# A change to a kernel

A Trainium2 kernel in raw Bass. Each change is traced through the code before it is run; then its result is given, and at the end why.

## The inputs

From the reference program:

~~~python
kernel_name = 'mk_gps_d1_gnn_r8_dd3b99'
~~~

The reference program's inputs, by name, type and shape:

~~~text
x: float32 [2500, 256]
src: int32 [42500]
dst: int32 [42500]
L0_gnn_W0: float32 [512, 256]
L0_gnn_b0: float32 [256]
L0_gnn_W1: float32 [512, 256]
L0_gnn_b1: float32 [256]
L0_gnn_W2: float32 [512, 256]
L0_gnn_b2: float32 [256]
L0_gnn_Wf: float32 [1024, 256]
L0_gnn_bf: float32 [256]
L0_mix_Wqkv: float32 [256, 768]
L0_mix_Wout: float32 [256, 256]
L0_mix_gamma: float32 [256]
L0_ffn_U_i: float32 [256, 256]
L0_ffn_V_i: float32 [256, 256]
L0_ffn_b_i: float32 [256]
L0_ffn_U_f: float32 [256, 256]
L0_ffn_V_f: float32 [256, 256]
L0_ffn_b_f: float32 [256]
L0_ffn_U_c: float32 [256, 256]
L0_ffn_V_c: float32 [256, 256]
L0_ffn_b_c: float32 [256]
L0_ffn_U_o: float32 [256, 256]
L0_ffn_V_o: float32 [256, 256]
L0_ffn_b_o: float32 [256]
~~~

## The kernel

This version passes the check below. Parts that the changes do not touch are left out, as marked.

~~~python
import concourse.bass as bass
from concourse import mybir
from contextlib import ExitStack
F32 = mybir.dt.float32
FP16 = mybir.dt.float16
I32 = mybir.dt.int32
U32 = mybir.dt.uint32
ALU = mybir.AluOpType
ACT = mybir.ActivationFunctionType
AX = mybir.AxisListType
ds = bass.ds
def graph_layer_kernel(nc, x, src, dst, W0, b0, W1, b1, W2, b2, Wf, bf, Wqkv, Wout, gamma,
                       U_i, V_i, b_i, U_f, V_f, b_f, U_c, V_c, b_c, U_o, V_o, b_o, out):
    P = nc.NUM_PARTITIONS
    N, D = x.shape
    E = src.shape[0]
    KH = D // P
    NT = -(-N // P)
    NP = NT * P
    LAST = N - (NT - 1) * P
    HEADS, DH = 8, 32
    SCALE = DH ** -0.5
    EPS = 1e-5
    LAYERS = 3
    G, GR = 4, 32
    UG, SU = 6, 3
    BG = UG * SU
    NG = BG * (-(-N // (BG * G)))
    NU = NG // UG
    ND = NG * G
    US = NT * G
    ET = -(-E // P)
    EL = E - (ET - 1) * P
    ER = (E - P) // GR + 2
    EB = -(-ER // P)
    NGP = -(-NG // 64) * 64
    HG = NGP // 2
    CW = 512
    CHUNKS = [(c, min(CW, ND - c)) for c in range(0, ND, CW)]
    CH, L, UN = 32, 80, 8
    USED = -(-N // L)
    WARM = 3
    SKIP = UN
    TOL = 2.0 ** -15
    GW = KH * CH
    assert CH * L == NP and (NT - 2) % 3 == 0
    y_dram = nc.dram_tensor("y_dram", (NP, 2 * D), FP16, kind="Internal").ap()
    ctx = ExitStack()
    with ctx:
        def sb(name, shape, dt):
            return ctx.enter_context(nc.sbuf_tensor(name, shape, dt))
        def sem(name):
            return ctx.enter_context(nc.semaphore(name))
        ps = [ctx.enter_context(nc.psum_tensor(f"bank{i}", [P, 512], F32)) for i in range(8)]
        X = sb("X", [P, NT, D], F32)
        hT = sb("hT", [P, KH, NP], F32)
        AT = sb("AT", [P, NT, ND], FP16)
        Yp = sb("Yp", [P, NT, 2, D], FP16)
# ... lines 59 to 61 left out
        Wcat = sb("Wcat", [P, 2, KH, 2 * D], F32)
        Wd = sb("Wd", [P, 2, KH, D], F32)
        tmp = sb("tmp", [P, KH, CW], F32)
# ... lines 65 to 71 left out
        rstd = sb("rstd", [P, NT], F32)
# ... lines 73 to 84 left out
        scale = sb("scale", [P, LAYERS, 2], I32)
        scale_f = scale[:, :, :].bitcast(F32)
# ... lines 87 to 89 left out
        yp32 = Yp[:, :, :, :].rearrange("p a b c -> p (a b c)").bitcast(F32)
        cut = [0]
        def early(n):
            cut[0] += n
            return at32[:, cut[0] - n:cut[0]]
        wqkv = early(KH * 3 * D).rearrange("p (k n) -> p k n", k=KH)
        wout = early(KH * D).rearrange("p (k n) -> p k n", k=KH)
        gam = early(D)
        bfb = early(D)
        kmax = early(D)
        kmaxb = early(D)
        kshift = early(2 * D).rearrange("p (b n) -> p b n", b=2)
        kexp = early(2 * D).rearrange("p (b n) -> p b n", b=2)
        kraw = early(NT * D).rearrange("p (t n) -> p t n", t=NT)
# ... lines 104 to 108 left out
        ctxw = early(KH * D).rearrange("p (k n) -> p k n", k=KH)
        qs = early(2 * D).rearrange("p (b n) -> p b n", b=2)
        qn = early(2 * D).rearrange("p (b n) -> p b n", b=2)
        qT = early(2 * D).rearrange("p (b k n) -> p b k n", b=2, k=KH)
        qmx = early(2 * 3 * HEADS).rearrange("p (b s h) -> p b s h", b=2, s=3)
        xn = early(2 * D).rearrange("p (b n) -> p b n", b=2)
        att = kraw
        cut2 = [0]
        def build(n32):
            cut2[0] += n32
            assert cut2[0] <= ND + ND // 2
            return rz[:, cut2[0] - n32:cut2[0]]
        onehot_u = build(2 * BG * US // 2).bitcast(FP16).rearrange("p (b g n) -> p b g n", b=2, g=BG)
        onehot_a = build(2 * BG * P // 2).bitcast(FP16).rearrange("p (b g n) -> p b g n", b=2, g=BG)
# ... lines 123 to 150 left out
        before = hist[:, :, 0:CH * L].rearrange("p k (c t) -> p k c t", t=L)
# ... lines 152 to 173 left out
        def chunks(ap, o, shift=0):
            return ap.rearrange("p (k c) o -> p k c o", k=KH)[:, :, 1 - shift:CH + 1 - shift, o]
# ... lines 176 to 182 left out
        ctx_den ctx_norm ctx_tr ctx_trc ctxw_done ctxw_copied
        q_done qmax_done qsub_done qexp_done qsum_done qrec_done qn_done qt_done qt_copied
        att_done att_copied att_bn att_stats att_std att_rstd att_n att_scaled att_added bf_added
        raw_set dve_step less_done starts_sum start_ready row_hot edge_fields fields_done
        inside_ready inside_sum counted_all owner_hot pair_ready hot_ready counts_done counts_stored
        cnt_done inv_a inv_done some_done
        wd_done y_done y_hi y_lo cat_added agg_done u_done t1_done t2_done t3_done h_done
        mean2_done norm_ready norm_sum scale_ready
        std2_done rstd2_done x2_bn x2_stat xn2_ready xt2_done xt2_copied
        u_loaded v_loaded gb_loaded g_done g_stored g_rest ident_done v_hi v_lo st_init
        cg_done ci_done co_done gi_done hc_done c_done tc_done new_done h_f32
        old_set h_kept preloaded end_diff end_total end_max end_tr end_flag shift_c noted
        gen_cols gen_hots gen_used y_stored gen_iota_ready graph_flag
        scan_done ht_done y_added out_stored warm_done""".split()
        S = {n: sem(n) for n in names}
# ... lines 198 to 203 left out
        XT = -(-(NT - 1) // (LAYERS + 1))
        ST, FT = 8, 12
        block = ctx.enter_context(nc.Block())
        def col(t):
            return slice(t * P, (t + 1) * P)
        NC = len(CHUNKS)
        def degree_bank(c):
            return ps[(4 + c) % 8]
        def edge_tiles(eng, body):
            body(0, P, True, False)
            with eng.Fori(1, ET - 1) as t:
                body(t, P, False, False)
            body(ET - 1, EL, False, True)
# ... lines 217 to 239 left out
        GB = 3 * KH
        def gate_columns(first, b, q):
            return xg[:, q, ds(first, UN), b, :]
        def gate_sums(b):
            return ps[6 + b % 2][:, 0:CH * UN].rearrange("p (c t) -> p t c", t=UN)
# ... lines 245 to 303 left out
        def _(pool):
# ... lines 305 to 316 left out
            nc.gpsimd.affine_select(out=hm, in_=hm, compare_op=ALU.is_ge, fill=0.0,
                                    base=DH - 1, pattern=[[DH, P // DH], [0, DH]], channel_multiplier=-1) \
                .then_inc(S["iota_ready"], 1)
            nc.gpsimd.iota(iota_i, [[1, NGP]], base=0, channel_multiplier=0).then_inc(S["iota_ready"], 1)
            pool.wait_ge(S["iota_ready"], 6)
            nc.gpsimd.tensor_scalar(begin[:, :], iota_i, float(G), 0.0, ALU.mult, ALU.add) \
                .then_inc(S["iota_ready"], 1)
# ... lines 324 to 327 left out
            nc.gpsimd.tensor_scalar(iota_a[:, :], iota_i[:, 0:P], 1.0, 1.0, ALU.mult, ALU.add) \
                .then_inc(S["iota_ready"], 1)
            pool.wait_ge(S["iota_ready"], 10)
            nc.gpsimd.iota(iota_i[:, 0:EB], [[P, EB]], base=0, channel_multiplier=1).then_inc(S["iota_ready"], 1)
            pool.wait_ge(S["iota_ready"], 11)
            nc.gpsimd.tensor_scalar(row_no[:, :], iota_i[:, 0:EB], 1.0, 0.0, ALU.mult, ALU.add) \
                .then_inc(S["iota_ready"], 1)
            pool.wait_ge(S["kmax_done"], NT + 1)
            nc.gpsimd.partition_all_reduce(kmaxb, kmax, P, bass.bass_isa.ReduceOp.max) \
                .then_inc(S["kmaxb_ready"], 1)
            pool.wait_ge(S["mixvec_loaded"], 32)
            pool.wait_ge(S["xn_ready"], NT)
            for t in range(NT):
                nc.gpsimd.tensor_tensor(X[:, t, :], X[:, t, :], bfb, ALU.add).then_inc(S["bf_added"], 1)
            for t in range(NT):
                pool.wait_ge(S["att_stats"], t + 1)
                nc.gpsimd.tensor_scalar(att[:, t, :], att[:, t, :], stat[:, t, 0:1], None, ALU.subtract) \
                    .then_inc(S["att_n"], 1)
                pool.wait_ge(S["att_n"], 2 * t + 1)
                nc.gpsimd.tensor_tensor(att[:, t, :], att[:, t, :], gam, ALU.mult).then_inc(S["att_n"], 1)
            for t in range(NT):
                pool.wait_ge(S["att_scaled"], t + 1)
                pool.wait_ge(S["bf_added"], t + 1)
                nc.gpsimd.tensor_tensor(X[:, t, :], X[:, t, :], att[:, t, :], ALU.add).then_inc(S["att_added"], 1)
            nc.gpsimd.iota(gen_iota[:, :], [[1, CW]], base=0, channel_multiplier=0) \
                .then_inc(S["gen_iota_ready"], 1)
            pool.wait_ge(S["graph_flag"], 1)
            exact = pool.value_load(flag[0:1, 1:2], min_val=0, max_val=1)
            def load_edges(p, gather):
                def body(t, rows, first, last):
                    n = p * ET + t
                    pool.wait_ge(S["gen_used"], n + 1)
                    if rows == P:
                        s_, d_ = src[ds(t * P, P)], dst[ds(t * P, P)]
                    else:
                        s_, d_ = src[(ET - 1) * P:E], dst[(ET - 1) * P:E]
                    pool.dma_start(gen_src[0:rows, :], s_.bitcast(U32).rearrange("(p o) -> p o", o=1)) \
                        .then_inc(S["gen_edges", p // NC], 16)
                    pool.dma_start(gen_dst[0:rows, :], d_.rearrange("(p o) -> p o", o=1)) \
                        .then_inc(S["gen_edges", p // NC], 16)
                    if gather:
                        pool.wait_ge(S["gen_edges", p // NC], (t + (p % NC * ET + 1)) * 32)
                        pool.sem_inc(S["noted"], 1)
                        nc.gpsimd.indirect_dma_start(
                            out=gen_rows[0:rows, :], out_offset=None, in_=y_dram[:, :],
                            in_offset=bass.IndirectOffsetOnAxis(ap=gen_src[0:rows, 0:1], axis=0)) \
                            .then_inc(S["gen_gathered", p // NC], 16)
                with nc.allow_non_contiguous_dma("edges to partitions"):
                    edge_tiles(pool, body)
            with pool.If(exact < 1):
                for c in range(NC):
                    load_edges(c, False)
                for l in range(LAYERS):
                    pool.wait_ge(S["y_lo"], (l + 1) * NT)
                    pool.dma_start(y_dram.rearrange("(s p) m -> p s m", p=P),
                                   Yp[:, :, :, :].rearrange("p s a m -> p s (a m)")).then_inc(S["y_stored"], 16)
# ... lines 384 to 397 left out
        def _(act):
            def transposed_copies(done, copied, dest):
                for t in range(NT):
                    act.wait_ge(S[done], t + 1)
                    nc.scalar.copy(dest[:, :, col(t)], ps[t % 2][:, 0:D].rearrange("p (k n) -> p k n", k=KH)) \
                        .then_inc(S[copied], 1)
# ... lines 404 to 420 left out
            act.wait_ge(S["ctx_tr"], 1)
            nc.scalar.copy(ctxT, ps[4][:, 0:D].rearrange("p (k n) -> p k n", k=KH)).then_inc(S["ctx_trc"], 1)
            act.wait_ge(S["ctxw_done"], 1)
            nc.scalar.copy(ctxw, ps[5][:, :].rearrange("p (k n) -> p k n", k=KH)).then_inc(S["ctxw_copied"], 1)
            for t in range(NT + 2):
                if t < NT:
# ... lines 427 to 432 left out
                        .then_inc(S["qt_copied"], 1)
                if t >= 2:
                    act.wait_ge(S["att_done"], t - 1)
                    nc.scalar.copy(att[:, t - 2, :], ps[6 + t % 2][:, 0:D]).then_inc(S["att_copied"], 1)
            act.wait_ge(S["att_stats"], NT + 1)
            nc.scalar.activation(rstd[:, :], mean[:, :], ACT.Sqrt).then_inc(S["att_std"], 1)
            def first_parts(l):
                act.wait_ge(S["scale_ready"], l + 1)
                if l == 0:
                    act.wait_ge(S["att_rstd"], 1)
                for t in range(NT):
                    n = l * NT + t
                    if l == 0:
                        act.wait_ge(S["att_n"], 2 * t + 2)
                        nc.scalar.activation(att[:, t, :], att[:, t, :], ACT.Identity, scale=rstd[:, t:t + 1]) \
                            .then_inc(S["att_scaled"], 1)
                    act.wait_ge(S["y_done"], n + 1)
                    nc.scalar.activation(Yp[:, t, 0, :], ps[t % 2][:, 0:D], ACT.Identity,
                                         scale=scale_f[:, l, 0:1]).then_inc(S["y_hi"], 1)
            first_parts(0)
            for n in range(NU):
                act.wait_ge(S["counts_done"], n + 1)
                nc.scalar.copy(AT[:, :, n * UG * G:(n + 1) * UG * G].rearrange("p s (g d) -> p s g d", d=G),
                               ps[n % 4][:, 0:UG * US].rearrange("p (g s d) -> p s g d", g=UG, s=NT)) \
                    .then_inc(S["counts_stored"], 1)
            for l in range(LAYERS):
                if l:
                    first_parts(l)
                for c, (c0, w) in enumerate(CHUNKS):
                    for k in range(KH):
                        n = (l * len(CHUNKS) + c) * KH + k
                        act.wait_ge(S["t3_done"], n + 1)
                        act.wait_ge(S["u_done"], l * len(CHUNKS) + c + 1)
                        nc.scalar.activation(hT[:, k, c0:min(c0 + w, NP)], tmp[:, k, 0:min(w, NP - c0)],
                                             ACT.Relu).then_inc(S["h_done"], 1)
            act.wait_ge(S["mean2_done"], 1)
            nc.scalar.activation(rstd[:, :], mean[:, :], ACT.Sqrt).then_inc(S["std2_done"], 1)
            act.wait_ge(S["gb_loaded"], 48)
            for t in range(NT):
# ... lines 472 to 476 left out
            def store_gates(m, first, b):
                act.wait_ge(S["g_done"], m + 1)
                nc.scalar.activation(gate_columns(first, b, 0), gate_sums(b), ACT.Identity,
                                     bias=gcol[:, b // KH, b % KH:b % KH + 1]).then_inc(S["g_stored"], 1)
# ... lines 481 to 496 left out
            def steps(r, first, end, full):
                lo, hi = first // UN, end // UN
                if not full:
                    with act.Fori(lo, hi - 1) as j:
                        for u in range(UN):
                            body(r, j, u, j * UN + UN)
                    for u in range(UN):
                        body(r, hi - 1, u, 0)
                    return
                with act.Fori(lo, hi) as j:
                    for u in range(UN):
                        body(r, j, u)
            rounds(act, steps, lambda r, look: None)
        @block.vector
        def _(dve):
# ... lines 512 to 518 left out
            def norm_stats(data, ready, done, stats):
                for t in range(NT):
                    ready(t)
                    if t >= 2:
                        dve.wait_ge(S[stats], t - 1)
                    nc.vector.bn_stats(bn6[:, t % 2, :], data[:, t, :]).then_inc(S[done], 1)
                    dve.wait_ge(S[done], t + 1)
                    nc.vector.bn_aggr(stat[:, t, :], bn6[:, t % 2, :]).then_inc(S[stats], 1)
                dve.wait_ge(S[stats], NT)
            def x_ready(t):
                if t % XT == 0 and t < NT - 1:
                    dve.wait_ge(S["x_loaded", t // XT], 16)
                if t == NT - 1:
                    dve.wait_ge(S["x_last_loaded"], 16)
# ... lines 533 to 544 left out
            def step(ins):
                done[0] += 1
                ins.then_inc(S["dve_step"], 1)
                dve.wait_ge(S["dve_step"], done[0])
            def rows_below():
                dve.wait_ge(S["edges_loaded"], 96)
                step(nc.vector.tensor_copy(first[:, :], draw[:, :, 0]))
                dve.wait_ge(S["iota_ready"], 12)
                for b in range(EB):
                    nc.vector.tensor_scalar(less[:, b, :], begin[:, :], first[:, b:b + 1], None, ALU.is_gt) \
                        .then_inc(S["less_done"], 1)
            def source_fields():
                nc.vector.tensor_scalar(f_i, sraw, log_p, log_g, ALU.arith_shift_right, ALU.arith_shift_left) \
                    .then_inc(S["edge_fields"], 1)
                nc.vector.tensor_scalar(f_j, draw, G - 1, None, ALU.bitwise_and).then_inc(S["edge_fields"], 1)
                dve.wait_ge(S["edge_fields"], 2)
                nc.vector.tensor_tensor(f_i, f_i, f_j, ALU.bitwise_or).then_inc(S["edge_fields"], 1)
                dve.wait_ge(S["edge_fields"], 3)
                nc.vector.tensor_copy(edge_u, f_i).then_inc(S["edge_fields"], 1)
            def other_fields():
                nc.vector.tensor_scalar(sraw, sraw, P - 1, None, ALU.bitwise_and).then_inc(S["edge_fields"], 1)
                nc.vector.tensor_scalar(draw, draw, log_g, None, ALU.arith_shift_right).then_inc(S["edge_fields"], 1)
                dve.wait_ge(S["edge_fields"], 6)
                nc.vector.tensor_copy(edge_a, sraw).then_inc(S["edge_fields"], 1)
                nc.vector.tensor_copy(edge_g, draw).then_inc(S["edge_fields"], 1)
            def start_rows():
                dve.wait_ge(S["starts_sum"], 1)
                for h in range(2):
                    nc.vector.tensor_scalar(start[:, h * HG:(h + 1) * HG], ps[h][:, 0:HG], -1.0, 0.0,
                                            ALU.add, ALU.max).then_inc(S["start_ready"], 1)
                dve.wait_ge(S["start_ready"], 2)
                for b in range(EB):
                    nc.vector.tensor_scalar(less[:, b, :], start[:, :], row_no[:, b:b + 1], None, ALU.is_equal) \
                        .then_inc(S["row_hot"], 1)
# ... lines 579 to 608 left out
                nc.vector.tensor_tensor(d_, d_, lower, ALU.subtract).then_inc(S["wd_done"], 1)
# ... lines 610 to 680 left out
            def heads(ap):
                return ap.rearrange("p (h c) -> p h c", c=DH)
            def spread(ap):
                return ap.unsqueeze(2).to_broadcast([P, HEADS, DH])
            for t in range(NT + 3):
# ... lines 686 to 703 left out
                if t >= 3:
                    dve.wait_ge(S["att_copied"], t - 2)
                    if t >= 5:
                        dve.wait_ge(S["att_stats"], t - 4)
                    nc.vector.bn_stats(bn6[:, b, :], att[:, t - 3, :]).then_inc(S["att_bn"], 1)
                if was:
                    dve.wait_ge(S["qrec_done"], t)
# ... lines 711 to 719 left out
            dve.wait_ge(S["att_std"], 1)
            nc.vector.reciprocal(rstd[:, :], rstd[:, :]).then_inc(S["att_rstd"], 1)
            def second_part(l, t):
                n = l * NT + t
                if l < LAYERS:
                    dve.wait_ge(S["y_hi"], n + 1)
                    nc.vector.scalar_tensor_tensor(out=Yp[:, t, 1, :], in0=ps[t % 2][:, 0:D],
                                                   scalar=scale_f[:, l, 0:1], in1=Yp[:, t, 0, :],
                                                   op0=ALU.mult, op1=ALU.subtract).then_inc(S["y_lo"], 1)
                else:
                    dve.wait_ge(S["y_done"], n + 1)
                dve.wait_ge(S["att_added"], t + 1 if l == 0 else NT)
                if l > 0:
                    dve.wait_ge(S["cat_added"], n + 1 - NT)
                nc.vector.tensor_tensor(X[:, t, :], X[:, t, :], ps[t % 2][:, D:2 * D], ALU.add) \
                    .then_inc(S["cat_added"], 1)
                if l == LAYERS:
                    dve.wait_ge(S["cat_added"], n + 1)
                    if t >= 2:
                        dve.wait_ge(S["x2_stat"], t - 1)
                    nc.vector.bn_stats(bn6[:, t % 2, :], X[:, t, :]).then_inc(S["x2_bn"], 1)
                    dve.wait_ge(S["x2_bn"], t + 1)
                    nc.vector.bn_aggr(stat[:, t, :], bn6[:, t % 2, :]).then_inc(S["x2_stat"], 1)
            for t in range(NT):
                second_part(0, t)
            def halves(ap, count):
                return ap.rearrange("p (n o) -> p n o", o=2).unsqueeze(1).to_broadcast([P, BG, count, 2])
            dve.wait_ge(S["pair_ready"], 4)
            for n in range(NG // BG):
                if n >= 2:
                    dve.wait_ge(S["counts_done"], (n - 1) * SU)
                g_ = slice(n * BG, (n + 1) * BG)
                for hot, iota, pair, w in ((onehot_u, iota_u, pair_u, US), (onehot_a, iota_a, pair_a, P)):
                    nc.vector.tensor_tensor(hot[:, n % 2].rearrange("p g (n o) -> p g n o", o=2),
                                            halves(iota[:, :], w // 2),
                                            pair[:, g_, :].unsqueeze(2).to_broadcast([P, BG, w // 2, 2]),
                                            ALU.is_equal).then_inc(S["hot_ready"], 1)
            dve.wait_ge(S["counts_done"], NU - SU)
            for d in range(G):
                nc.vector.tensor_scalar(owner_hot[d], owner[:, 0:NG], float(d + 1), None, ALU.is_equal) \
                    .then_inc(S["owner_hot"], 1)
            def bounds(c, n, by_place=False):
                c0, w = CHUNKS[c]
                dve.wait_ge(S["cnt_done"], n)
                count, above, any_ = degree_bank(c)[:, 0:w], inv[:, c0:c0 + w], some[:, c0:c0 + w]
                if by_place:
                    count = count.rearrange("p (d g) -> p g d", d=G)
                    above, any_ = (ap.rearrange("p (g d) -> p g d", d=G) for ap in (above, any_))
                nc.vector.tensor_scalar(above, count, 1.0, None, ALU.max).then_inc(S["inv_a"], 1)
                nc.vector.tensor_scalar(any_, count, 1.0, None, ALU.min).then_inc(S["some_done"], 1)
            def inverse(c):
                c0, w = CHUNKS[c]
                nc.vector.reciprocal(inv[:, c0:c0 + w], inv[:, c0:c0 + w]).then_inc(S["inv_done"], 1)
            dve.wait_ge(S["counts_done"], NU)
            for c in range(NC):
                bounds(c, NC, True)
            dve.wait_ge(S["inv_a"], NC)
            def hot_rows(p):
                c0, w = CHUNKS[p % NC]
                def body(t, rows, first, last):
                    n = p * ET + t
                    dve.wait_ge(S["gen_edges", p // NC], (t + (p % NC * ET + 1)) * 32)
                    nc.vector.tensor_scalar(gen_col[0:rows, :], gen_dst[0:rows, :], -float(c0), None, ALU.add) \
                        .then_inc(S["gen_cols"], 1)
                    dve.wait_ge(S["gen_cols"], n + 1)
                    nc.vector.tensor_scalar(gen_hot[0:rows, 0:w], gen_iota[0:rows, 0:w], gen_col[0:rows, 0:1],
                                            None, ALU.is_equal).then_inc(S["gen_hots"], 1)
                edge_tiles(dve, body)
            for l in range(LAYERS + 1):
# ... lines 789 to 793 left out
                if l == 0:
                    dve.wait_ge(S["graph_flag"], 1)
                    exact = dve.value_load(flag[0:1, 1:2], min_val=0, max_val=1)
                    with dve.If(exact < 1):
                        dve.wait_ge(S["gen_iota_ready"], 1)
                        for c in range(NC):
                            hot_rows(c)
                            bounds(c, NC + c + 1)
                        dve.wait_ge(S["inv_a"], 2 * NC)
                        dve.nop()
                    dve.nop()
                    inverse(0)
                    inverse(1)
                for c, (c0, w) in enumerate(CHUNKS):
                    m = l * len(CHUNKS) + c
                    with dve.If(exact < 1):
                        hot_rows(NC + m)
                        dve.nop()
                    dve.wait_ge(S["agg_done"], m + 1)
                    if l == 0:
                        dve.wait_ge(S["inv_done"], c + 1)
                    if c:
                        dve.wait_ge(S["h_done"], m * KH)
                    else:
                        dve.wait_ge(S["y_lo"], (l + 1) * NT)
                    for k in range(KH):
                        nc.vector.scalar_tensor_tensor(
                            out=tmp[:, k, 0:w], in0=ps[(2 if c % 2 == 0 else 6) + k][:, 0:w],
                            scalar=scale_f[:, l, 1:2], in1=inv[:, c0:c0 + w], op0=ALU.mult, op1=ALU.mult) \
                            .then_inc(S["t1_done"], 1)
                    dve.wait_ge(S["u_done"], m + 1)
                    for k in range(KH):
                        dve.wait_ge(S["t1_done"], m * KH + k + 1)
                        nc.vector.tensor_tensor(tmp[:, k, 0:w], tmp[:, k, 0:w], ps[4 + k][:, 0:w],
                                                ALU.add).then_inc(S["t2_done"], 1)
                    for k in range(KH):
                        dve.wait_ge(S["t2_done"], m * KH + k + 1)
                        nc.vector.scalar_tensor_tensor(out=tmp[:, k, 0:w], in0=tmp[:, k, 0:w],
                                                       scalar=bcol[:, l, k:k + 1], in1=some[:, c0:c0 + w],
                                                       op0=ALU.add, op1=ALU.mult).then_inc(S["t3_done"], 1)
                    if l == 0 and c + 2 < NC:
                        inverse(c + 2)
# ... lines 836 to 841 left out
            dve.wait_ge(S["std2_done"], 1)
            nc.vector.reciprocal(rstd[:, :], rstd[:, :]).then_inc(S["rstd2_done"], 1)
            dve.wait_ge(S["rstd2_done"], 1)
            def normalized(t):
                if t >= 2:
                    dve.wait_ge(S["xt2_done"], t - 1)
                nc.vector.tensor_scalar(xn2[:, t % 2], X[:, t, :], stat[:, t, 0:1], rstd[:, t:t + 1],
                                        ALU.subtract, ALU.mult).then_inc(S["xn2_ready"], 1)
# ... lines 850 to 854 left out
            def gate_rests(m, first, b):
                dve.wait_ge(S["g_stored"], m + 1)
                nc.vector.scalar_tensor_tensor(out=gate_columns(first, b, 1), in0=gate_sums(b),
                                               scalar=gcol[:, b // KH, b % KH:b % KH + 1],
                                               in1=gate_columns(first, b, 0), op0=ALU.add, op1=ALU.subtract) \
                    .then_inc(S["g_rest"], 1)
# ... lines 861 to 870 left out
            def kc(ap):
                return ap.rearrange("p (k c) -> p k c", k=KH)
            def body(r, j, u, full, gates_of=None):
# ... lines 874 to 886 left out
                                             0.0, ALU.mult, ALU.add).then_inc(S["c_done"], 1)
                if gates_of is not None and 1 <= u <= GB:
                    gate_rests(j * GB + (u - 1), gates_of, u - 1)
                if full:
                    m = (r - 1) * L + j * UN
                    nc.vector.tensor_scalar(old_h, kept, -1.0, None, ALU.mult).then_inc(S["old_set"], 1)
                    dve.wait_ge(S["old_set"], m + (u + 1))
                    dve.wait_ge(S["tc_done"], n + (u + 1))
                    nc.vector.tensor_tensor_scan(news[:, new], factors_h.rearrange("p n o -> p (n o)"),
                                                 terms_h.rearrange("p n o -> p (n o)"),
                                                 0.0, ALU.mult, ALU.add).then_inc(S["new_done"], 1)
                else:
                    dve.wait_ge(S["tc_done"], n + (u + 1))
                    nc.vector.tensor_tensor(chunks(new_h[new], 1), go, tc, ALU.mult).then_inc(S["new_done"], 1)
                nc.vector.tensor_tensor(h_out, go, tc, ALU.mult).then_inc(S["h_f32"], 1)
# ... lines 902 to 904 left out
            def steps(r, first, end, full):
                lo, hi = first // UN, end // UN
                if not full:
                    with dve.Fori(lo, hi - 1) as j:
                        for u in range(UN):
                            body(r, j, u, False, j * UN + UN)
                    for u in range(UN):
                        body(r, hi - 1, u, False, 0)
                    return
                with dve.Fori(lo, hi) as j:
                    for u in range(UN):
                        body(r, j, u, True)
# ... lines 917 to 946 left out
        def _(pe):
            def transposes(ready, done, copied, src_):
                for t in range(NT):
                    pe.wait_ge(S[ready], t + 1)
                    if t >= 2:
                        pe.wait_ge(S[copied], t - 1)
                    for k in range(KH):
                        ins = nc.tensor.transpose(ps[t % 2][:, col(k)], src_[:, t % 2, col(k)], ident[:, :])
                    ins.then_inc(S[done], 1)
            pe.wait_ge(S["iota_ready"], 10)
            transposes("xn_ready", "xt_done", "xt_copied", xn)
            def node_product(bank, t, w, off=0):
                for k in range(KH):
                    ins = nc.tensor.matmul(bank[:, off:off + w.shape[2]], hT[:, k, col(t)], w[:, k, :],
                                           start=(k == 0), stop=(k == KH - 1))
                return ins
            def sum_norms(l):
                pe.wait_ge(S["norm_ready"], l + 1)
                nc.tensor.matmul(ps[1][:, 0:3], ones_f[:, :], norms[:, :], start=True, stop=True) \
                    .then_inc(S["norm_sum"], 1)
# ... lines 967 to 989 left out
            def q_product(t):
                if t >= 2:
                    pe.wait_ge(S["qsub_done"], t - 1)
                node_product(ps[t % 2], t, wqkv[:, :, 0:D]).then_inc(S["q_done"], 1)
# ... lines 994 to 1034 left out
                    if t >= 4:
                        pe.wait_ge(S["att_copied"], t - 3)
                    for k in range(KH):
                        ins = nc.tensor.matmul(ps[6 + t % 2][:, 0:D], qT[:, t % 2, k, :], ctxw[:, k, :],
                                               start=(k == 0), stop=(k == KH - 1))
                    ins.then_inc(S["att_done"], 1)
            def y_tiles(l):
                if l < LAYERS:
                    pe.wait_ge(S["wcat_loaded", l], 16)
                pe.wait_ge(S["wf_loaded", l], 16)
                if l < LAYERS:
                    pe.wait_ge(S["scale_ready"], l + 1)
                for t in range(NT):
                    n = l * NT + t
                    if l and t * P % CW == 0:
                        pe.wait_ge(S["h_done"], ((l - 1) * NC + t * P // CW + 1) * KH)
                    if n >= 2:
                        pe.wait_ge(S["cat_added"], n - 1)
                    if l < LAYERS:
                        ins = node_product(ps[t % 2], t, Wcat[:, l % 2, :, :])
                    else:
                        ins = node_product(ps[t % 2], t, Wcat[:, l % 2, :, D:2 * D], D)
                    ins.then_inc(S["y_done"], 1)
            pe.wait_ge(S["qsub_done"], NT)
            y_tiles(0)
            def degrees(c):
                c0, w = CHUNKS[c]
                n = w // G
                for d in range(G):
                    ins = nc.tensor.matmul(degree_bank(c)[:, d * n:(d + 1) * n], ones_h[:, :],
                                           owner_hot[d][:, c0 // G:c0 // G + n], start=True, stop=True)
                ins.then_inc(S["cnt_done"], 1)
            def edge_products(p, outs):
                w = CHUNKS[p % NC][1]
                def body(t, rows, first, last):
                    n = p * ET + t
                    pe.wait_ge(S["gen_hots"], n + 1)
                    if p >= NC:
                        pe.wait_ge(S["gen_gathered", p // NC], (t + (p % NC * ET + 1)) * 16)
                    for i, (bank, lhs, begin, end) in enumerate(outs):
                        ins = nc.tensor.matmul(bank[:, 0:w], lhs[0:rows], gen_hot[0:rows, 0:w],
                                               start=first and begin, stop=last and end)
                    ins.then_inc(S["gen_used"], 1)
                edge_tiles(pe, body)
            for n in range(NU):
                if n % SU == 0:
                    pe.wait_ge(S["hot_ready"], 2 * (n // SU + 1))
                if n >= 4:
                    pe.wait_ge(S["counts_stored"], n - 3)
                for i in range(UG):
                    g = n % SU * UG + i
                    ins = nc.tensor.matmul(ps[n % 4][:, i * US:(i + 1) * US], onehot_a[:, n // SU % 2, g, :],
                                           onehot_u[:, n // SU % 2, g, :], start=True, stop=True)
                ins.then_inc(S["counts_done"], 1)
            pe.wait_ge(S["counts_stored"], NU)
            for c in range(NC):
                pe.wait_ge(S["owner_hot"], G)
                degrees(c)
            for l in range(LAYERS + 1):
# ... lines 1094 to 1097 left out
                if l == 0:
                    pe.wait_ge(S["graph_flag"], 1)
                    exact = pe.value_load(flag[0:1, 1:2], min_val=0, max_val=1)
                    with pe.If(exact < 1):
                        pe.sem_inc(S["gen_used"], 1)
                        pe.wait_ge(S["some_done"], NC)
                        for c in range(NC):
                            edge_products(c, [(degree_bank(c), ones_h, True, True)])
                            pe.drain().then_inc(S["cnt_done"], 1)
                        pe.wait_ge(S["some_done"], 2 * NC)
                        pe.drain()
                    pe.nop()
                pe.wait_ge(S["y_lo"], (l + 1) * NT)
                pe.wait_ge(S["wd_done"], l + 1)
                for c, (c0, w) in enumerate(CHUNKS):
                    m = l * len(CHUNKS) + c
# ... lines 1114 to 1116 left out
                    def block_products(s, start, stop):
                        for part in range(2):
                            for k in range(KH):
                                lhs = Yp[:, ds(s, 1), part, col(k)].rearrange("p s n -> p (s n)")
                                rhs = AT[:, ds(s, 1), c0:c0 + w].rearrange("p s n -> p (s n)")
                                ins = nc.tensor.matmul(ps[base + k][:, 0:w], lhs, rhs,
                                                       start=start and part == 0, stop=stop and part == 1)
                        return ins
# ... lines 1125 to 1145 left out
            def transpose(t):
                pe.wait_ge(S["xn2_ready"], t + 1)
                if t >= 2:
                    pe.wait_ge(S["xt2_copied"], t - 1)
                for k in range(KH):
                    ins = nc.tensor.transpose(ps[4 + t % 2][:, col(k)], xn2[:, t % 2, col(k)], ident[:, :])
                ins.then_inc(S["xt2_done"], 1)
            for t in range(NT):
                transpose(t)
            def gate_products(m, first, b):
                if isinstance(m, int) and m < 2:
                    pe.wait_ge(S["xt2_copied"], NT)
                    pe.wait_ge(S["u_loaded"], 48)
                else:
                    pe.wait_ge(S["g_rest"], m - 1)
                for k in range(KH):
                    ins = nc.tensor.matmul(ps[6 + b % 2][:, 0:CH * UN].rearrange("p (c t) -> p c t", t=UN),
                                           Ucat[:, k, col(b)],
                                           hT[:, k, :].rearrange("p (c t) -> p c t", t=L)[:, :, ds(first, UN)],
                                           start=(k == 0), stop=(k == KH - 1))
                ins.then_inc(S["g_done"], 1)
# ... lines 1167 to 1171 left out
            def preload(u, t):
                for g in range(3):
                    for q in range(2):
                        part = xg[:, q, ds(t, 1), g * KH:(g + 1) * KH, :].rearrange("p t b c -> p (t b c)")
                        nc.tensor.matmul(ps[2 * g + u % 2][:, 0:GW], ident_h[:, :], part,
                                         start=q == 0, stop=False, skip_group_check=True)
            def preload_old(u, row, first):
                for b in range(3 * KH):
                    bank, o = ps[b // KH * 2 + u % 2], b % KH * CH
                    for k in range(KH):
                        for w in (Vhi, Vlo):
                            ins = nc.tensor.matmul(bank[:, o:o + CH], w[:, k, col(b)],
                                                   rows_h[:, k, ds(row, 1), first:first + CH]
                                                   .rearrange("p t c -> p (t c)"),
                                                   start=False, stop=False, skip_group_check=True)
                ins.then_inc(S["preloaded"], 1)
# ... lines 1188 to 1190 left out
                def add(b):
                    bank, o = ps[b // KH * 2 + u % 2], b % KH * CH
                    for k in range(KH):
                        ins = nc.tensor.matmul(bank[:, o:o + CH], Vhi[:, k, col(b)],
                                               chunks(new_h[u % 2], 1, shift)[:, k], start=False,
                                               stop=k == KH - 1, skip_group_check=True)
                    return ins
# ... lines 1198 to 1231 left out
            def after(r, look):
                if look is not None:
                    pe.wait_ge(S["end_max"], look)
                    nc.tensor.transpose(ps[6][0:1, 0:P], moved[:, 0:1], ident[:, :]).then_inc(S["end_tr"], 1)
# ... lines 1236 to 1245 left out
_INS = ["x", "src", "dst", "L0_gnn_W0", "L0_gnn_b0", "L0_gnn_W1", "L0_gnn_b1", "L0_gnn_W2", "L0_gnn_b2",
# ... lines 1247 to 1249 left out
def kernel(**inputs):
# ... lines 1251 to 1255 left out
    for name in _INS:
        a = np.ascontiguousarray(inputs[name])
        arrays[f"in_{name}"] = a
        args.append(nc.dram_tensor(f"in_{name}", a.shape, mybir.dt.from_np(a.dtype), kind="ExternalInput").ap())
    out = nc.dram_tensor("out", inputs["x"].shape, F32, kind="ExternalOutput").ap()
# ... lines 1261 to 1264 left out
~~~

## The check

Each version is built for the chip and then run in the instruction-level simulator with its race detector on. The run must end, and the outputs must be finite and agree with the reference within bounds. A version can fail by a data race, a semaphore race, a deadlock, NaN or inf, wrong values, a read of memory that it has not written, or a refusal by the build. The simulator fills memory that was never written with NaN and refuses most reads of bytes that still belong to an earlier tile.

## Change 1, to the kernel above

~~~diff
--- before.py
+++ after.py
@@ -94,7 +94,8 @@
             return at32[:, cut[0] - n:cut[0]]
         wqkv = early(KH * 3 * D).rearrange("p (k n) -> p k n", k=KH)
         wout = early(KH * D).rearrange("p (k n) -> p k n", k=KH)
-        gam = early(D)
+        gam = tmp[:, 1, 0:D]
+        added = tmp[:, 0, :].rearrange("p (b n) -> p b n", b=2)
         bfb = early(D)
         kmax = early(D)
         kmaxb = early(D)
@@ -112,7 +113,7 @@
         qT = early(2 * D).rearrange("p (b k n) -> p b k n", b=2, k=KH)
         qmx = early(2 * 3 * HEADS).rearrange("p (b s h) -> p b s h", b=2, s=3)
         xn = early(2 * D).rearrange("p (b n) -> p b n", b=2)
-        att = kraw
+        att = yp32[:, 0:NT * D].rearrange("p (t n) -> p t n", t=NT)
         cut2 = [0]
         def build(n32):
             cut2[0] += n32
@@ -186,7 +187,7 @@
         raw_set dve_step less_done starts_sum start_ready row_hot edge_fields fields_done
         inside_ready inside_sum counted_all owner_hot pair_ready hot_ready counts_done counts_stored
         cnt_done inv_a inv_done some_done
-        wd_done y_done y_hi y_lo cat_added agg_done u_done t1_done t2_done t3_done h_done
+        wd_done y_done y_hi y_lo cat_copied cat_added agg_done u_done t1_done t2_done t3_done h_done
         mean2_done norm_ready norm_sum scale_ready
         std2_done rstd2_done x2_bn x2_stat xn2_ready xt2_done xt2_copied
         u_loaded v_loaded gb_loaded g_done g_stored g_rest ident_done v_hi v_lo st_init
@@ -207,6 +208,8 @@
         def col(t):
             return slice(t * P, (t + 1) * P)
         NC = len(CHUNKS)
+        def tiles_ahead(n):
+            return [t for t in range(NT) if n % SU == 0 and t * (NU // SU) // NT == n // SU]
         def degree_bank(c):
             return ps[(4 + c) % 8]
         def edge_tiles(eng, body):
@@ -345,10 +348,18 @@
                     .then_inc(S["att_n"], 1)
                 pool.wait_ge(S["att_n"], 2 * t + 1)
                 nc.gpsimd.tensor_tensor(att[:, t, :], att[:, t, :], gam, ALU.mult).then_inc(S["att_n"], 1)
-            for t in range(NT):
+            def add_attention(t):
                 pool.wait_ge(S["att_scaled"], t + 1)
                 pool.wait_ge(S["bf_added"], t + 1)
                 nc.gpsimd.tensor_tensor(X[:, t, :], X[:, t, :], att[:, t, :], ALU.add).then_inc(S["att_added"], 1)
+            add_attention(0)
+            add_attention(1)
+            for t in range(NT):
+                pool.wait_ge(S["cat_copied"], t + 1)
+                pool.wait_ge(S["att_added"], t + 1)
+                nc.gpsimd.tensor_tensor(X[:, t, :], X[:, t, :], added[:, t % 2], ALU.add).then_inc(S["cat_added"], 1)
+                if t + 2 < NT:
+                    add_attention(t + 2)
             nc.gpsimd.iota(gen_iota[:, :], [[1, CW]], base=0, channel_multiplier=0) \
                 .then_inc(S["gen_iota_ready"], 1)
             pool.wait_ge(S["graph_flag"], 1)
@@ -436,25 +447,37 @@
                     nc.scalar.copy(att[:, t - 2, :], ps[6 + t % 2][:, 0:D]).then_inc(S["att_copied"], 1)
             act.wait_ge(S["att_stats"], NT + 1)
             nc.scalar.activation(rstd[:, :], mean[:, :], ACT.Sqrt).then_inc(S["att_std"], 1)
+            def first_part(l, t):
+                n = l * NT + t
+                act.wait_ge(S["y_done"], n + 1)
+                if l == 0:
+                    act.wait_ge(S["att_added"], t + 1)
+                nc.scalar.activation(Yp[:, t, 0, :], ps[t % 2][:, 0:D], ACT.Identity, scale=scale_f[:, l, 0:1]) \
+                    .then_inc(S["y_hi"], 1)
+            def scale_attention(t):
+                act.wait_ge(S["att_n"], 2 * t + 2)
+                nc.scalar.activation(att[:, t, :], att[:, t, :], ACT.Identity, scale=rstd[:, t:t + 1]) \
+                    .then_inc(S["att_scaled"], 1)
+            act.wait_ge(S["scale_ready"], 1)
+            act.wait_ge(S["att_rstd"], 1)
+            scale_attention(0)
+            scale_attention(1)
+            for n in range(NU):
+                for t in tiles_ahead(n):
+                    first_part(0, t)
+                    if t >= 2:
+                        act.wait_ge(S["cat_added"], t - 1)
+                    nc.scalar.copy(added[:, t % 2], ps[t % 2][:, D:2 * D]).then_inc(S["cat_copied"], 1)
+                    if t + 2 < NT:
+                        scale_attention(t + 2)
+                act.wait_ge(S["counts_done"], n + 1)
+                nc.scalar.copy(AT[:, :, n * UG * G:(n + 1) * UG * G].rearrange("p s (g d) -> p s g d", d=G),
+                               ps[2 + n % 4][:, 0:UG * US].rearrange("p (g s d) -> p s g d", g=UG, s=NT)) \
+                    .then_inc(S["counts_stored"], 1)
             def first_parts(l):
                 act.wait_ge(S["scale_ready"], l + 1)
-                if l == 0:
-                    act.wait_ge(S["att_rstd"], 1)
                 for t in range(NT):
-                    n = l * NT + t
-                    if l == 0:
-                        act.wait_ge(S["att_n"], 2 * t + 2)
-                        nc.scalar.activation(att[:, t, :], att[:, t, :], ACT.Identity, scale=rstd[:, t:t + 1]) \
-                            .then_inc(S["att_scaled"], 1)
-                    act.wait_ge(S["y_done"], n + 1)
-                    nc.scalar.activation(Yp[:, t, 0, :], ps[t % 2][:, 0:D], ACT.Identity,
-                                         scale=scale_f[:, l, 0:1]).then_inc(S["y_hi"], 1)
-            first_parts(0)
-            for n in range(NU):
-                act.wait_ge(S["counts_done"], n + 1)
-                nc.scalar.copy(AT[:, :, n * UG * G:(n + 1) * UG * G].rearrange("p s (g d) -> p s g d", d=G),
-                               ps[n % 4][:, 0:UG * US].rearrange("p (g s d) -> p s g d", g=UG, s=NT)) \
-                    .then_inc(S["counts_stored"], 1)
+                    first_part(l, t)
             for l in range(LAYERS):
                 if l:
                     first_parts(l)
@@ -728,9 +751,9 @@
                                                    op0=ALU.mult, op1=ALU.subtract).then_inc(S["y_lo"], 1)
                 else:
                     dve.wait_ge(S["y_done"], n + 1)
-                dve.wait_ge(S["att_added"], t + 1 if l == 0 else NT)
-                if l > 0:
-                    dve.wait_ge(S["cat_added"], n + 1 - NT)
+                if l == 0:
+                    return
+                dve.wait_ge(S["cat_added"], n + 1 - NT)
                 nc.vector.tensor_tensor(X[:, t, :], X[:, t, :], ps[t % 2][:, D:2 * D], ALU.add) \
                     .then_inc(S["cat_added"], 1)
                 if l == LAYERS:
@@ -740,8 +763,7 @@
                     nc.vector.bn_stats(bn6[:, t % 2, :], X[:, t, :]).then_inc(S["x2_bn"], 1)
                     dve.wait_ge(S["x2_bn"], t + 1)
                     nc.vector.bn_aggr(stat[:, t, :], bn6[:, t % 2, :]).then_inc(S["x2_stat"], 1)
-            for t in range(NT):
-                second_part(0, t)
+            dve.wait_ge(S["bf_added"], NT)
             def halves(ap, count):
                 return ap.rearrange("p (n o) -> p n o", o=2).unsqueeze(1).to_broadcast([P, BG, count, 2])
             dve.wait_ge(S["pair_ready"], 4)
@@ -754,6 +776,8 @@
                                             halves(iota[:, :], w // 2),
                                             pair[:, g_, :].unsqueeze(2).to_broadcast([P, BG, w // 2, 2]),
                                             ALU.is_equal).then_inc(S["hot_ready"], 1)
+                for t in tiles_ahead(n * SU):
+                    second_part(0, t)
             dve.wait_ge(S["counts_done"], NU - SU)
             for d in range(G):
                 nc.vector.tensor_scalar(owner_hot[d], owner[:, 0:NG], float(d + 1), None, ALU.is_equal) \
@@ -816,6 +840,8 @@
                         dve.wait_ge(S["h_done"], m * KH)
                     else:
                         dve.wait_ge(S["y_lo"], (l + 1) * NT)
+                    if m == 0:
+                        dve.wait_ge(S["cat_added"], NT)
                     for k in range(KH):
                         nc.vector.scalar_tensor_tensor(
                             out=tmp[:, k, 0:w], in0=ps[(2 if c % 2 == 0 else 6) + k][:, 0:w],
@@ -890,8 +916,8 @@
                 if full:
                     m = (r - 1) * L + j * UN
                     nc.vector.tensor_scalar(old_h, kept, -1.0, None, ALU.mult).then_inc(S["old_set"], 1)
+                    dve.wait_ge(S["tc_done"], n + (u + 1))
                     dve.wait_ge(S["old_set"], m + (u + 1))
-                    dve.wait_ge(S["tc_done"], n + (u + 1))
                     nc.vector.tensor_tensor_scan(news[:, new], factors_h.rearrange("p n o -> p (n o)"),
                                                  terms_h.rearrange("p n o -> p (n o)"),
                                                  0.0, ALU.mult, ALU.add).then_inc(S["new_done"], 1)
@@ -1038,25 +1064,32 @@
                         ins = nc.tensor.matmul(ps[6 + t % 2][:, 0:D], qT[:, t % 2, k, :], ctxw[:, k, :],
                                                start=(k == 0), stop=(k == KH - 1))
                     ins.then_inc(S["att_done"], 1)
-            def y_tiles(l):
+            def node_weights(l):
                 if l < LAYERS:
                     pe.wait_ge(S["wcat_loaded", l], 16)
                 pe.wait_ge(S["wf_loaded", l], 16)
                 if l < LAYERS:
                     pe.wait_ge(S["scale_ready"], l + 1)
+            def y_tile(l, t):
+                n = l * NT + t
+                if l and t * P % CW == 0:
+                    pe.wait_ge(S["h_done"], ((l - 1) * NC + t * P // CW + 1) * KH)
+                if n >= 2 and l == 0:
+                    pe.wait_ge(S["y_lo"], n - 1)
+                    pe.wait_ge(S["cat_copied"], n - 1)
+                elif n >= 2:
+                    pe.wait_ge(S["cat_added"], n - 1)
+                if l < LAYERS:
+                    ins = node_product(ps[t % 2], t, Wcat[:, l % 2, :, :])
+                else:
+                    ins = node_product(ps[t % 2], t, Wcat[:, l % 2, :, D:2 * D], D)
+                ins.then_inc(S["y_done"], 1)
+            def y_tiles(l):
+                node_weights(l)
                 for t in range(NT):
-                    n = l * NT + t
-                    if l and t * P % CW == 0:
-                        pe.wait_ge(S["h_done"], ((l - 1) * NC + t * P // CW + 1) * KH)
-                    if n >= 2:
-                        pe.wait_ge(S["cat_added"], n - 1)
-                    if l < LAYERS:
-                        ins = node_product(ps[t % 2], t, Wcat[:, l % 2, :, :])
-                    else:
-                        ins = node_product(ps[t % 2], t, Wcat[:, l % 2, :, D:2 * D], D)
-                    ins.then_inc(S["y_done"], 1)
+                    y_tile(l, t)
             pe.wait_ge(S["qsub_done"], NT)
-            y_tiles(0)
+            node_weights(0)
             def degrees(c):
                 c0, w = CHUNKS[c]
                 n = w // G
@@ -1077,13 +1110,15 @@
                     ins.then_inc(S["gen_used"], 1)
                 edge_tiles(pe, body)
             for n in range(NU):
+                for t in tiles_ahead(n):
+                    y_tile(0, t)
                 if n % SU == 0:
                     pe.wait_ge(S["hot_ready"], 2 * (n // SU + 1))
                 if n >= 4:
                     pe.wait_ge(S["counts_stored"], n - 3)
                 for i in range(UG):
                     g = n % SU * UG + i
-                    ins = nc.tensor.matmul(ps[n % 4][:, i * US:(i + 1) * US], onehot_a[:, n // SU % 2, g, :],
+                    ins = nc.tensor.matmul(ps[2 + n % 4][:, i * US:(i + 1) * US], onehot_a[:, n // SU % 2, g, :],
                                            onehot_u[:, n // SU % 2, g, :], start=True, stop=True)
                 ins.then_inc(S["counts_done"], 1)
             pe.wait_ge(S["counts_stored"], NU)
~~~

### Trace

1. The diff, in order.
- `gam` becomes `tmp[:, 1, 0:D]`. A new `added` is `tmp[:, 0, :]` as two rows of D.
- `att` moves from `kraw` (in `at32`) to `yp32`.
- New semaphore `cat_copied`; new helper `tiles_ahead(n)`.
- Pool: `add_attention(t)` two tiles ahead, then `X += added`, which increments `cat_added`.
- ACT: `first_part`, a copy of `ps[t % 2][:, D:2 * D]` into `added`, `scale_attention(t + 2)`, all inside the counts loop. Count banks are `ps[2 + n % 4]`.
- DVE: `second_part(0, t)` returns after `y_lo` and moves into the one-hot loop. A `bf_added` wait is new. A `cat_added` wait comes at m == 0. Two waits in the scan body swap.
- PE: `node_weights`, `y_tile` inside the counts loop, waits on `y_lo` and `cat_copied`, count banks 2 to 5.

2. Shapes. `HEADS, DH = 8, 32` and `CW = 512` fit D = 256, KH = 2. `CH * L == NP` gives NP = 2560, NT = 20. `added` is 2 x 256 fp32, exactly row 0 of `tmp`; `gam` is the first half of row 1. They are disjoint. `Yp` holds 20 x 2 x 256 fp16 = 20 x 256 fp32 per partition, so `att[:, t, :]` covers exactly `Yp[:, t, 0:2, :]`. No allocation grows, and `early` uses less.

3. Can `Yp` overwrite an `att` tile still in use? ACT waits `y_done` and, for l == 0, `att_added >= t + 1` before it writes `Yp[:, t, 0, :]`. `att_added` number t + 1 is Pool's last read of that tile. DVE's `y_lo` write waits `y_hi >= n + 1`. Neighbouring tiles share no bytes. The statistics read on DVE precedes `att_stats`, which Pool waits for before changing the tile. This is closed by the `att_added` wait.

4. Earlier users of `yp32` and `tmp` lie in lines 123 to 150 and in the left-out loads and `weight_norms`. Those lines are not shown, so no fault is claimed there. `pair`, `owner` and the iotas were live after `Yp` was filled in the old order, so they cannot lie in `Yp`.

5. What in `at32` is live when `counts_stored` copies write `AT`? `att` and `gam` are gone from it. `bfb` stays, and Pool reads it until `bf_added` = 20. DVE waits `bf_added >= NT` before the first one-hot, hence before `counts_done` and any `AT` write. `qT` and `ctxw` are read by PE for `att_done`; ACT copied those results and passed `att_stats >= NT + 1` before its loop.

6. The tile schedule. For N near 2500, ceil(N/72) = 35, NG = 630, NU = 105, NU // SU = 35. `t * 35 // 20` gives groups 0, 1, 3, 5, ..., t = 10 at 17, t = 18 at 31, t = 19 at 33. All are below 35 and distinct, so all 20 tiles run once on each engine, in order.

7. First trips, for deadlock. ACT scales tiles 0 and 1, and Pool makes `att_added` 1 and 2. PE does y tile 0 and waits `hot_ready >= 2`. DVE makes both one-hots of group 0 before it waits `y_hi >= 1`. ACT gets `y_done` 1 and `att_added` 1, writes hi, copies `added[0]`, scales tile 2, then waits `counts_done >= 1`. PE supplies it. Pool takes `cat_copied` 1, adds, and does attention tile 2 once `att_scaled` is 3.

8. A middle trip, t = 10 in group 17. PE waits `y_lo >= 9` and `cat_copied >= 9`, which are tile 8 of group 14. DVE's tile 8 needs `y_hi` 9, which ACT gives at unit 42, after `counts_done` 42. PE had issued units 0 to 41 by then. DVE group 17 waits `counts_done >= 48`, all units of groups 0 to 15, which PE finishes before unit 51. ACT waits `cat_added >= 9`; Pool needs `cat_copied` 9 and its own earlier `att_added` 9. `att_added >= 11` needs `att_scaled` 11, issued by ACT after copying tile 8. There is no cycle.

9. The last trip, t = 19 in group 33. ACT waits `cat_added >= 18` and makes `cat_copied` 20; Pool reaches `cat_added` 20. DVE finishes groups 33 and 34 and waits `counts_done >= 102`, which PE reaches with no further tile. It ends.

10. `added` slots. Before writing slot t % 2, ACT waits `cat_added >= t - 1`, Pool's read of tile t - 2. Pool waits `cat_copied >= t + 1` for the write. The DVE `tmp` write at m == 0 waits `cat_added >= NT`. Pool's `gam` reads precede `att_n`, ACT waits on that, and Pool waits `att_scaled` before its adds, so `gam` is covered too. Pool touches SBUF only, which is legal.

11. `X` and `cat_added` with two incrementing engines. Pool waits `bf_added` and then `att_added` between its writes. DVE gives its first `cat_added` increment in layer 1, after the m == 0 wait for 20, so counts 1 to 20 are Pool's alone. PE at n = 20 waits 19 and at n = 22 waits 21. The removed `att_added` wait is covered by Pool's own.

12. PSUM reuse. Counts in 2 to 5 reuse a bank after `counts_stored >= n - 3`. ACT wrote `qT` from its transpose bank before the attention products. Tiles in banks 0 and 1 are overwritten after `y_lo` and `cat_copied` of tile t - 2. `degrees(4)` writes bank 0: PE has `counts_stored` NU, later in ACT's FIFO than the copy of tile 18, and `owner_hot`, later in DVE's FIFO than its read. The Trainium skill's PSUM page calls both queues strict FIFO.

13. Do ACT and DVE read one bank together? DVE starts on `ps[t % 2][:, 0:D]` after `y_hi`, while ACT issues `nc.scalar.copy(added[:, t % 2], ps[t % 2][:, D:2 * D])` right behind the increment. Nothing orders these two reads. The Trainium skill's PSUM page says two engines reading one bank and quadrant at once raise `PSUM_COLLISION` on the chip, disjoint columns included. The check is the simulator's detector. Both accesses are reads and leave the bank unchanged, so stored values do not depend on their order. Whether the detector reports read against read is not shown. This stays open as the main risk.

14. The swapped waits: both `tc_done` and `old_set` are still met before the scan. `tc_done` comes from work that does not need `old_h` in any printed line, and `old_set` is already issued. No cycle is printed.

15. Weighing. Deadlock, slot reuse, aliasing and the shared semaphore close on explicit waits. The riskiest new access is `Yp` over `att`, closed by `act.wait_ge(S["att_added"], t + 1)`. The one remaining candidate is the unordered read pair in bank t % 2, a bank conflict if the detector counts reads. It changes no bytes, so the forecast leans to a pass, with a bank conflict as the alternative.

Verdict before the run: it passes the check (chance of passing: 62 in 100).

### Result

The version failed with a data race.

~~~text
PsumBankConflict: PSUM bank conflict (core 0): DVE READ(bank0) and the earlier Activation READ(bank0) both use PSUM bank 0, partitions 0-31, and nothing orders them: the earlier instruction is Activation instruction #148 and engine DVE is only synchronized with Activation instructions through #147.
Prior Instruction I-1412 : ACT TensorCopy out=[dt.float32@tmp_set:[[1024, 128], [1, 256]]] in=[dt.float32@bank0_set+256:[[512, 128], [1, 256]]]  update:S[cat_copied]++1
Current Instruction I-3368 : DVE TensorScalarPtr wait:S[y_hi]>=1 out=[dt.float16@Yp_set+256:[[10240, 128], [1, 256]]] in=[dt.float32@bank0_set:[[512, 128], [1, 256]], dt.float32@scale_set:[[6, 128], [1, 1]], dt.float16@Yp_set:[[10240, 128], [1, 256]]] op0=AluOpType.mult reverse0=False op1=AluOpType.subtract reverse1=False apply_transpose=False is_tensor_scalar_addr=False is_scalar_tensor_tensor=True is_tensor_tensor_scan=False negate_second_output=False  update:S[y_lo]++1
~~~

## Trying a fix

Step 13 found this read pair. `DVE READ(bank0)` is I-3368, released by `S[y_hi]>=1`; the ACT copy I-1412, instruction #148, increments `cat_copied` one instruction later. DVE must wait for that increment; the same slip recurs on all 20 tiles in banks 0 and 1.

~~~diff
--- before.py
+++ after.py
@@ -747,4 +747,6 @@
                 if l < LAYERS:
                     dve.wait_ge(S["y_hi"], n + 1)
+                    if l == 0:
+                        dve.wait_ge(S["cat_copied"], t + 1)
                     nc.vector.scalar_tensor_tensor(out=Yp[:, t, 1, :], in0=ps[t % 2][:, 0:D],
                                                    scalar=scale_f[:, l, 0:1], in1=Yp[:, t, 0, :],
~~~

Count t + 1 of `cat_copied` is the ACT copy of tile t, so the DVE read follows it; ACT returns to that bank only after PE has waited for `y_lo`. The new wait adds no cycle: the copy needs `cat_added >= t - 1`, which Pool supplies without the `y_lo` of tile t. Later layers have no such copy. The remaining risk is a second fault hidden behind this early one, chiefly in left-out users of banks 4 and 5, `tmp` or `Yp`. Chance of passing: 86 in 100.

The patched version passed the check.

The pass confirms that the missing order between DVE and ACT was the only fault the check found. The patched version was not run on a chip. Waiting for `cat_copied` cures the fault with a completion order. It gives up the overlap of DVE's rest computation with ACT's copy of the same tile. The swap of the `tc_done` and `old_set` waits was not tested alone.

## Why change 1 failed

The deciding rule is in the Trainium skill's PSUM page: two engines may not use one bank and 32-partition quadrant at once, reads and disjoint columns included. Before the change ACT read each tile's bank once, in the instruction that incremented `y_hi`, and DVE read both halves itself afterwards, so that single wait was enough.

The fault is real for the hardware when the reads overlap: the page measured ScalarE-read with VectorE-read raising `PSUM_COLLISION`, and colliding readers mostly got wrong data. This kernel on a chip: not run.

The trace in hindsight. Step 13 found the pair and then let it go: "Both accesses are reads and leave the bank unchanged, so stored values do not depend on their order." The same step had cited the page's rule that such reads collide. The result shows that the detector tests bank use rather than changed bytes. Step 15 repeated the error with "It changes no bytes".

Step 12 leaned on strict FIFO for bank reuse by `degrees(4)`. PE's own `y_lo` and `cat_copied` waits reach only tile 17, so for tile 18 in bank 0 the order does rest on the in-order ACT and DVE queues, as stated. The patched version passed with that order unchanged.

To carry over. When a PSUM read moves to another engine, check every pair of engines on that bank and quadrant, read against read and disjoint columns included. A wait on an engine's first read does not cover a second read issued after that increment.
